# A change to a kernel

A Trainium2 kernel in raw Bass. Each change is traced through the code before it is run; then its result is given, and at the end why.

## The inputs

From the reference program:

~~~python
kernel_name = 'mk_gps_d1_gnn_r16_6e3821'
~~~

The reference program's inputs, by name, type and shape:

~~~text
x: float32 [6250, 256]
src: int32 [106250]
dst: int32 [106250]
edge_attr_64: float32 [106250, 64]
L0_gnn_W: float32 [320, 256]
L0_gnn_b: float32 [256]
L0_gnn_gamma: float32 [256]
L0_gnn_beta: float32 [256]
L0_mix_Wqkv: float32 [1536, 256]
L0_mix_Wout: float32 [256, 512]
L0_mix_bout: float32 [256]
L0_ffn_router_w: float32 [32, 256]
L0_ffn_router_b: float32 [32]
L0_ffn_W1: float32 [32, 256, 64]
L0_ffn_b1: float32 [32, 64]
L0_ffn_W2: float32 [32, 64, 256]
L0_ffn_b2: float32 [32, 256]
~~~

## The kernel

This version passes the check below. Parts that the changes do not touch are left out, as marked.

~~~python
from contextlib import ExitStack
import numpy as np
import concourse.bass as bass
from concourse import mybir
ALU = mybir.AluOpType
ACT = mybir.ActivationFunctionType
AX = mybir.AxisListType
F32 = mybir.dt.float32
F32R = mybir.dt.float32r
I32 = mybir.dt.int32
P = 128
N_NODES = 6250
D = 256
KC = D // P
N_EDGES = 106250
D_EDGE = 64
NT = -(-N_NODES // P)
X_LOADS = [(0, 2), (2, 7)] + [(t, t + 7) for t in range(7, NT, 7)]
# ... lines 19 to 25 stand in the diff
PAIR = GROUPS // 2
TILES = GROUPS * QUADS
GROUP_EDGES = QUADS * P
SUPER_EDGES = GROUPS * GROUP_EDGES
NS = 2 * -(-N_EDGES // (2 * SUPER_EDGES))
# ... lines 31 to 35 left out
RAW_CHUNKS = 5
RAW = RAW_CHUNKS * GROUPS
RAW_GROUP = 8
A_TILES = NT + RAW
RAW_LOADS = [(t, min(t + RAW_GROUP, A_TILES)) for t in range(NT, A_TILES, RAW_GROUP)]
A_LOADS = X_LOADS + RAW_LOADS
# ... lines 42 to 44 left out
KV_UNITS = 2 * NT
KV_AT = 4
CB = 3
CN = NT // CB
C_LAST = NT - CB * (CN - 1)
C_FIRST = NI - CN
STEPS = 2 * QUADS
HEADS = 8
DH = 64
INNER = HEADS * DH
PAIRS = INNER // P
EXPERTS = 32
HID = 64
MEAN, RSTD, NODE = D, D + 1, D + 2
ROW = D + 4
PACK = KC * HID + D + 1
PICK = KC * HID + D
SLOT_TILES = (NT * P + EXPERTS * (P - 1)) // P
PAD_DST = 1 << 20
NO_NODE = 1 << 20
LN_EPS = 1e-5
GNN_EPS = 1e-3
HEAD_EPS = LN_EPS
def program(nc, x, attr, src, dst, base_group, base_row, w_gnn, b_gnn, gamma, beta, wq, wk_t, wv_t,
            wout_t, bout, router_t, router_b, experts, out):
    with ExitStack() as ctx:
        def sb(name, shape, dt=F32):
            return ctx.enter_context(nc.sbuf_tensor(name, shape, dt))
        def sem(name):
            return ctx.enter_context(nc.semaphore(name))
        y_dram = nc.dram_tensor("y_dram", [NT * P, D], F32).ap()
        xt_dram = nc.dram_tensor("xt_dram", [NT, P, D], F32).ap()
        sorted_in = nc.dram_tensor("sorted_in", [SLOT_TILES * P, ROW], F32).ap()
        x_tiles = x.rearrange("(t p) c -> p t c", p=P)
        xt_tiles = xt_dram.rearrange("t p c -> p t c")
        slot_tiles = sorted_in.rearrange("(t p) c -> p t c", p=P)
        y_tiles = y_dram.rearrange("(t p) c -> p t c", p=P)
        banks = ctx.enter_context(nc.psum_tensor("banks", [P, 8, 512], F32))
        acc = sb("acc", [P, NT + 1, D])
        ident = sb("ident", [P, P])
        iota = sb("iota", [P, D])
        eps = sb("eps", [P, 2])
        row = sb("row", [P, 1])
        tri = sb("tri", [P, P])
        ones = sb("ones", [P, P])
        gamma_rows = sb("gamma_rows", [P, D])
        rb_rows = sb("rb_rows", [P, EXPERTS])
        router = sb("router", [P, KC, EXPERTS])
        dst_i = sb("dst_i", [P, NS * TILES], I32)
        src_i = sb("src_i", [P, NS * TILES], I32)
        base_i = sb("base_i", [P, NS * GROUPS], I32)
# ... lines 96 to 104 stand in the diff
        tile_iota_i = sb("tile_iota_i", [P, SLOT_TILES], I32)
        node_rows = sb("node_rows", [P, NT, ROW])
        kv_space = node_rows.rearrange("p t c -> p (t c)")
# ... lines 108 to 116 left out
        wkv = in_rows([KC, 2 * INNER])
# ... lines 118 to 122 left out
        wq_sb = in_rows([PAIRS, D])
# ... lines 124 to 129 left out
        window_work = squares[:, 0:NS * TILES].rearrange("p (s t) -> p s t", t=TILES)
        empty_row = sb("empty_row", [P, ROW])
        tick = sem("tick")
        consts_landed = sem("consts_landed")
        first_landed = sem("first_landed")
# ... lines 135 to 143 stand in the diff
        x_landed = [sem(f"x_landed{h}") for h in range(2)]
        measured = sem("measured")
# ... lines 146 to 153 stand in the diff
        y_made = sem("y_made")
        zeroed = sem("zeroed")
        acc_cleared = sem("acc_cleared")
# ... lines 157 to 159 left out
        node_work = sb("node_work", [P, 4 * C_LAST, D])
        class Buffers:
            mix_xt = node_work[:, 0:C_LAST, :]
            x_rows = node_work[:, C_LAST:2 * C_LAST, :]
            w_mix = sb("w_mix", [P, KC, D])
            stats = sb("c_stats", [P, C_LAST, 6])
            moments = sb("c_moments", [P, C_LAST, 2])
            rstd = sb("c_rstd", [P, C_LAST])
# ... lines 168 to 174 left out
            ones = sb("ones_count", [P, P], F32R)
            bias = sb("bias", [P, D])
            ranks = sb("ranks", [P, C_LAST, EXPERTS])
            work = sb("slot_work", [P, C_LAST, EXPERTS])
            slot_f = sb("slot_f", [P, C_LAST])
            offsets = sb("offsets", [P, 3, EXPERTS])
            after = sb("after", [EXPERTS, 1])
# ... lines 182 to 191 left out
            upto_e = sb("upto_e", [EXPERTS, P])
            lane_rows = sb("lane_rows", [EXPERTS, P])
# ... lines 194 to 199 stand in the diff
        slot_i = sb("slot_i", [P, NT], I32)
        owner = sb("owner", [P, SLOT_TILES])
        b2_rows = sb("b2_rows", [P, D])
        b1_rows = sb("b1_rows", [EXPERTS, HID])
        class Semaphores:
            nodes_landed = sem("nodes_landed")
            rows_landed = sem("node_rows_landed")
            rows_biased = sem("rows_biased")
            rows_added = sem("rows_added")
# ... lines 209 to 213 left out
            inverted = sem("nodes_inverted")
            centred = sem("centred")
            xf_made = sem("xf_made")
            turned = sem("nodes_turned")
# ... lines 218 to 237 left out
        S = Semaphores()
# ... lines 239 to 253 left out
        def region(j, m):
            if m == C_LAST:
                return banks[:, j:j + 1, 0:D]
            return banks[:, 2:3, j * D:(j + 1) * D] if j < 2 else banks[:, 3:4, 0:D]
# ... lines 258 to 288 left out
        def c_load(sp, n, k, m=CB):
# ... lines 290 to 293 left out
        def c_load_rows(sp, n, k, m=CB):
# ... lines 295 to 297 left out
        def c_mix(pe, n, k, tiles, m=CB):
# ... lines 299 to 301 left out
            for j in tiles:
                out_j = flat(region(j, m))
# ... lines 304 to 351 left out
        def c_copy(act, k, part, m=CB):
# ... lines 353 to 364 left out
        def c_moments(dve, n, k, which, m=CB):
# ... lines 366 to 379 left out
        def c_root(act, k, which, m=CB):
            act.wait_ge(S.aggregated, k * 2 + which + 1)
            act.activation(c_buf.rstd[:, 0:m], c_buf.moments[:, 0:m, 1], ACT.Sqrt,
                           bias=eps[:, 1 - which:2 - which]).then_inc(S.rooted, 1)
        def c_invert(dve, k, which, m=CB):
            dve.wait_ge(S.rooted, k * 2 + which + 1)
            dve.reciprocal(c_buf.rstd[:, 0:m], c_buf.rstd[:, 0:m]).then_inc(S.inverted, 1)
            dve.wait_ge(S.inverted, k * 2 + which + 1)
# ... lines 388 to 394 left out
        def c_rows_bias(dve, k, m=CB):
            dve.wait_ge(S.rows_landed, k * 16 + 16)
            dve.tensor_tensor(c_buf.x_rows[:, 0:m, :], c_buf.x_rows[:, 0:m, :], c_buf.bias[:, None, :].to_broadcast([P, m, D]),
                              ALU.add).then_inc(S.rows_biased, 1)
        def c_sum(dve, n, k, m=CB):
# ... lines 400 to 414 stand in the diff
                dve.wait_ge(S.turned, k * 2)
            dve.tensor_copy(c_rows(n, m)[:, :, MEAN], c_buf.moments[:, 0:m, 0])
            dve.tensor_copy(c_rows(n, m)[:, :, RSTD], c_buf.rstd[:, 0:m])
# ... lines 418 to 421 left out
        def c_choose(dve, n, k, m=CB):
# ... lines 423 to 427 left out
            dve.tensor_reduce(best, logits, AX.X, ALU.max).then_inc(S.choosing, 1)
# ... lines 429 to 434 left out
            dve.tensor_reduce(best, choice, AX.X, ALU.max).then_inc(S.choosing, 1)
            dve.wait_ge(S.choosing, k * 3 + 3)
            dve.tensor_tensor(chosen, choice, best[:, :, None].to_broadcast(wide), ALU.is_equal).then_inc(S.chosen, 1)
# ... lines 438 to 443 left out
            def link(ins, i):
                ins.then_inc(S.page_steps, 1)
                dve.wait_ge(S.page_steps, k * 4 + i)
# ... lines 447 to 484 left out
        def c_slots(dve, n, k, m=CB):
            def link(ins, i):
                ins.then_inc(S.slot_steps, 1)
                dve.wait_ge(S.slot_steps, k * 5 + i)
            wide = [P, m, EXPERTS]
            work, ranks = c_buf.work[:, 0:m, :], c_buf.ranks[:, 0:m, :]
# ... lines 491 to 535 left out
        with ExitStack() as ctx_b:
            def sb_b(name, shape, dt=F32):
                return ctx_b.enter_context(nc.sbuf_tensor(name, shape, dt))
            w_edge = sb_b("w_edge", [P, D])
# ... lines 540 to 551 stand in the diff
            w_node = place_mask
            b_rows = window[:, 0, :]
            mask_space = mask.rearrange("p h t w -> p (h t w)")
# ... lines 555 to 562 stand in the diff
                return max(0, lo - 8 + (t - lo) // 2) if t < NT else RAW_STATS + (t - NT) // 2
            def average_at(i):
                lo, hi = A_LOADS[i]
                return max(0, lo - 5) if lo < NT else stats_at(i, hi - 1)
# ... lines 567 to 574 stand in the diff
                return GROUPS if n < NC - QUADS else LAST_GROUPS
            head_var = sb_b("head_var", [P, 2 * HEADS])
            kv_scale = sb_b("kv_scale", [P, HEADS])
            wkv_mean = sb_b("wkv_mean", [P, KC * 2 * HEADS])
# ... lines 579 to 592 left out
            centred_weights = sem("centred_weights")
# ... lines 594 to 597 left out
            heads_rooted = sem("heads_rooted")
# ... lines 599 to 606 left out
            w_mix_made = sem("w_mix_made")
# ... lines 608 to 613 stand in the diff
            FIND_MISSED = C_FIRST * STEPS
            assert MIX_WEIGHTS + 1 < FIND_MISSED
# ... lines 616 to 622 left out
            HALF = RING // 2
# ... lines 624 to 638 left out
            node = sb_b("node", [P, HALF], I32)
            assert C_LAST == 4
            slot_xf = c_buf.xf.rearrange("p (q a) d -> p q a d", a=2)
# ... lines 642 to 648 stand in the diff
            b1_pairs = sb_b("b1_pairs", [P, SLOT_TILES // 2])
            more_f = sb_b("more_f", [P, 1])
            more_i = sb_b("more_i", [P, 1], I32)
# ... lines 652 to 668 left out
            def run_sync(sp, begin, end, done=0):
                def load(i, part, first=False):
                    if not first:
                        sp.wait_ge(result_made, (i + done) * HALF + (part + 1) * LOAD // 2 - HALF)
                    sp.dma_start(slot_rows[:, part * LOAD:(part + 1) * LOAD, :],
                                 slot_tiles[:, bass.ds(i * RING + part * LOAD, LOAD), :]).then_inc(rows_landed[part], 16)
# ... lines 675 to 690 left out
            def run_tensor(pe, begin, end, done=0):
# ... lines 692 to 710 left out
                def second_layer(i, q, first=False):
# ... lines 712 to 714 left out
                    for a in range(2):
                        rows = slice(a * HID, (a + 1) * HID)
                        pe.matmul(banks[:, 4 + q % 2 * 2 + a, 0:D], chosen_rows[rows, q % PICKED, :], b2_split[rows, :], start=True, stop=False)
                    pe.wait_ge(hidden_t_made, (i + done) * HALF + q + 1)
                    for a in range(2):
                        rows = slice(a * HID, (a + 1) * HID)
# ... lines 721 to 739 left out
            def run_scalar(act, begin, end, done=0):
# ... lines 741 to 752 left out
                def relu_hidden(i, q, first=False):
# ... lines 754 to 756 left out
                    act.activation(hidden_t[:, q % 2, :], banks[:, 2 + q % 2, 0:P], ACT.Relu,
                                   bias=b1_pairs[:, bass.ds(i * HALF + q, 1)]).then_inc(hidden_t_made, 1)
# ... lines 759 to 845 left out
            def begin_vector(dve, again):
                steps = 0
                def link(ins):
                    nonlocal steps
                    steps += 1
                    ins.then_inc(d_steps, 1)
                    dve.wait_ge(d_steps, again * 4 + steps)
# ... lines 853 to 858 left out
                for a in range(2):
                    rows = slice(a * HID, (a + 1) * HID)
# ... lines 861 to 865 left out
                for block in range(1, BLOCKS, 2):
                    lanes = slice(block * EXPERTS, (block + 1) * EXPERTS)
                    ins = dve.tensor_tensor(b2_split[lanes, :], b2_rows[lanes, :], b2_split[lanes, :], ALU.subtract)
                ins.then_inc(biases_made, 1)
                if not again:
                    dve.wait_ge(S.turned, 2 * CN)
                    dve.wait_ge(segments_summed, NC)
            with nc.Block(no_gpsimd_drain=True) as block:
                @block.sync
                def _(sp):
                    def load(s):
                        h = s % 2
                        if s >= 2:
                            sp.wait_ge(edge_summed, (s - 1) * QUADS)
                        tiles = attr[:, s:s + 1, :].rearrange("d s (k a ge) -> d (s k) a ge", k=QUADS, a=2)
                        for a in range(2):
                            sp.dma_start(attr_sb[a * D_EDGE:(a + 1) * D_EDGE, h].rearrange("d k g e -> d k (g e)"),
                                         tiles[:, :, a, :]).then_inc(attr_landed[h], 16)
# ... lines 884 to 917 stand in the diff
                    sp.dma_start(rb_rows[:, :], router_b.to_broadcast([P, EXPERTS])).then_inc(consts_landed, 16)
# ... lines 919 to 926 stand in the diff
                        s = supertile_at(n, -5)
# ... lines 928 to 931 left out
                        if n == 0:
                            sp.wait_ge(zeroed, 2)
# ... lines 934 to 950 left out
                def _(pool):
# ... lines 952 to 963 left out
                    def load_x(i):
                        lo, hi = X_LOADS[i]
# ... lines 966 to 1011 left out
                def _(pe):
                    def edge_products(n):
# ... lines 1014 to 1018 left out
                        for g in range(PAIR):
                            for a in range(2):
                                rows = slice(a * D_EDGE, (a + 1) * D_EDGE)
# ... lines 1022 to 1042 left out
                    def keys_values(u):
                        t, part = divmod(u, 2)
# ... lines 1045 to 1051 stand in the diff
                        for k in range(KC):
                            ins = pe.matmul(banks[:, 2 + u % 2, :], kv_xt[:, t % KV, k * P:(k + 1) * P],
                                            wkv[:, k, part * INNER:(part + 1) * INNER], start=(k == 0), stop=(k == KC - 1))
                        ins.then_inc(kv_multiplied, 1)
                    def dots(t):
                        pe.wait_ge(v_scaled, t + 1)
                        for h in range(HEADS):
                            lanes = slice(h % 2 * DH, (h % 2 + 1) * DH)
# ... lines 1060 to 1063 left out
                    def mix_dots():
                        pe.wait_ge(dots_masked, 1)
                        for q in range(PAIRS):
                            ins = pe.matmul(banks[:, 6 + q // 2, (q % 2) * D:(q % 2 + 1) * D], dots_blocks[:, q, :], wo_sb[:, q, :],
                                            start=True, stop=True)
# ... lines 1069 to 1100 stand in the diff
                        multiply(j)
                    pe.wait_ge(w_edge_landed, 32)
                    pe.wait_ge(y_made, A_TILES)
                    edge_products(0)
                    for n in range(NC):
                        if n + 1 < NC:
                            edge_products(n + 1)
                        if n >= SS_LAG:
                            segment_sums(n - SS_LAG)
# ... lines 1110 to 1115 stand in the diff
                        if u >= 5 and u % 2 == 1 and (u - 5) // 2 < NT:
                            dots((u - 5) // 2)
# ... lines 1118 to 1121 left out
                        if n == FIND_MISSED + STEPS:
                            pe.wait_ge(c_ready, 1)
                            pe.matmul(banks[:, 7, P:P + 1], ones[:, :], miss_sum[:, 0:1], start=True, stop=True).then_inc(miss_found, 1)
# ... lines 1125 to 1194 left out
                def _(dve):
                    def add_products(n):
# ... lines 1197 to 1201 left out
                        dve.tensor_tensor(m, m, banks[:, 0:2, :], ALU.add).then_inc(msg_added, 1)
                    def make_mask(s):
                        if s >= 2:
                            dve.wait_ge(segments_summed, (s - 1) * QUADS)
                        dve.tensor_tensor(mask[:, s % 2, :, :], iota[:, None, 0:WINDOW].to_broadcast([P, TILES, WINDOW]),
                                          rel[:, s, :, None].to_broadcast([P, TILES, WINDOW]), ALU.is_equal).then_inc(mask_made, 1)
                    def make_place(s):
                        if s >= 2:
                            dve.wait_ge(placed, s - 1)
                        dve.tensor_scalar(place_mask[:, s % 2, :], iota[:, :], place[:, s:s + 1], None,
                                          ALU.is_equal).then_inc(place_made, 1)
                    def add_blocks(s):
                        block = dve.value_load(block_i[0:1, s:s + 1], min_val=0, max_val=NT - 1)
# ... lines 1215 to 1220 stand in the diff
                        dve.wait_ge(squared, t + 1)
                        if t >= 1:
                            dve.wait_ge(scale_made, t)
                        dve.tensor_reduce(head_var[:, :], squares.rearrange("p (g d) -> p g d", d=DH), AX.X, ALU.add).then_inc(var_summed, 1)
                    def scale_values(t):
                        dve.wait_ge(heads_rooted, t + 1)
                        dve.reciprocal(head_var[:, :], head_var[:, :]).then_inc(heads_inverted, 1)
# ... lines 1228 to 1230 left out
                        dve.tensor_tensor(kv_scale[:, :], head_var[:, 0:HEADS], head_var[:, HEADS:2 * HEADS], ALU.mult).then_inc(scale_made, 1)
# ... lines 1232 to 1235 left out
                        dve.tensor_tensor(scaled_v[:, r, :].rearrange("p (g d) -> p g d", d=DH), kv[:, r, 0:INNER].rearrange("p (g d) -> p g d", d=DH),
                                          kv_scale[:, :, None].to_broadcast([P, HEADS, DH]), ALU.mult).then_inc(v_scaled, 1)
                    steps = 0
                    def link(ins, done=1):
                        nonlocal steps
                        steps += done
                        ins.then_inc(b_steps, 1)
                        dve.wait_ge(b_steps, steps)
                    def mask_dots():
# ... lines 1245 to 1247 left out
                        for h in range(2):
                            lanes = slice(h * DH, (h + 1) * DH)
                            ins = dve.tensor_copy(dots_blocks[lanes, :, lanes], dots_heads[lanes, :, lanes])
                        ins.then_inc(dots_masked, 1)
                    def make_bias():
# ... lines 1253 to 1255 left out
                        for block in range(BLOCKS):
                            lanes = slice(block * EXPERTS, (block + 1) * EXPERTS)
# ... lines 1258 to 1264 left out
                    def find_missed(c):
                        dst_s = dst_i.rearrange("p (s t) -> p s t", t=TILES)
                        wide = [P, NS, TILES]
                        work = window_work
# ... lines 1269 to 1283 left out
                        if c == 5:
# ... lines 1285 to 1291 left out
                            dve.memset(node_rows[:, :, NODE + 1:ROW], 0.0).then_inc(c_ready, 1)
                            dve.wait_ge(c_ready, 1)
                    def stats_of(t):
                        for i, (lo, hi) in enumerate(X_LOADS):
                            if t == lo:
                                dve.wait_ge(x_landed[i % 2], 16 * (i // 2 + 1))
                        for i, (lo, hi) in enumerate(RAW_LOADS):
                            if t == lo:
                                dve.wait_ge(raw_landed[i], 16 * (hi - lo))
                        dve.bn_stats(stats[:, t, :], x_of(t)).then_inc(measured, 1)
                    def average(i):
                        lo, hi = A_LOADS[i]
                        dve.wait_ge(measured, hi)
                        for t in range(lo, hi):
                            ins = dve.bn_aggr(moments[:, t, :], stats[:, t, :])
                        ins.then_inc(averaged, 1)
                    def scale_and_shift(i):
# ... lines 1309 to 1328 stand in the diff
                        average(i)
                        scale_and_shift(i)
                    def prepare(c):
                        if c == 0:
                            dve.wait_ge(consts_made, 7)
                            link(dve.tensor_copy(iota[:, :], iota_i[:, :]))
# ... lines 1335 to 1341 stand in the diff
                                                   base_f[:, :, None, :].to_broadcast([P, NS, QUADS, GROUPS]), ALU.subtract))
                        if c == 3:
                            link(dve.tensor_scalar(block_i[:, :], base_i.rearrange("p (s g) -> p s g", g=GROUPS)[:, :, 0], 7, None,
                                                   ALU.arith_shift_right))
                            link(dve.tensor_copy(block_f[:, :], block_i[:, :]))
                        if c == 4:
                            link(dve.tensor_scalar(block_f[:, :], block_f[:, :], float(NT - 1), 0.0, ALU.min, ALU.max))
# ... lines 1349 to 1364 stand in the diff
                            for t in range(lo, hi):
                                if j == stats_at(i, t):
                                    stats_of(t)
                            if j == average_at(i):
# ... lines 1369 to 1392 stand in the diff
                        s = supertile_at(n, -1)
# ... lines 1394 to 1399 left out
                        if s is not None:
# ... lines 1401 to 1406 stand in the diff
                        if u >= 3 and u % 2 == 1 and (u - 3) // 2 < NT:
# ... lines 1408 to 1481 left out
                def _(act):
                    def silu(n):
                        c = n % RING_CHUNKS
                        act.wait_ge(msg_added, n + 1)
                        act.activation(msg[:, c, :, :], msg[:, c, :, :], ACT.Silu).then_inc(silu_done, 1)
                    def copy_window(s):
                        act.wait_ge(segments_summed, (s + 1) * QUADS)
                        if s >= 2:
                            act.wait_ge(placed, s - 1)
                        act.copy(window[:, s % 2, :], banks[:, 4 + s % 2, 0:D]).then_inc(window_copied, 1)
                    def copy_kv(u):
# ... lines 1493 to 1497 left out
                        act.copy(kv[:, r, part * INNER:(part + 1) * INNER], banks[:, 2 + u % 2, :]).then_inc(kv_copied, 1)
                    def square(t):
                        act.wait_ge(kv_copied, (t + 1) * 2)
                        if t >= 1:
                            act.wait_ge(var_summed, t)
# ... lines 1503 to 1544 stand in the diff
                            if u % 2 == 0:
# ... lines 1546 to 1551 left out
                        if n == MIX_DOTS:
                            act.wait_ge(dots_out_summed, 1)
                            act.copy(dots_out[:, :, :].rearrange("p (b q) d -> p b (q d)", b=2), banks[:, 6:8, :]).then_inc(dots_out_copied, 1)
                        if n == MIX_WEIGHTS:
                            act.wait_ge(w_mix_summed, 1)
                            act.mul(c_buf.w_mix[:, :, :], banks[:, 6, :].rearrange("p (k d) -> p k d", k=KC), 1.0 / N_NODES).then_inc(w_mix_made, 1)
# ... lines 1558 to 1790 left out
~~~

## The check

Each version is built for the chip and then run in the instruction-level simulator with its race detector on. The run must end, and the outputs must be finite and agree with the reference within bounds. A version can fail by a data race, a semaphore race, a deadlock, NaN or inf, wrong values, a read of memory that it has not written, or a refusal by the build. The simulator fills memory that was never written with NaN and refuses most reads of bytes that still belong to an earlier tile.

## Change 1, to the kernel above

~~~diff
--- before.py
+++ after.py
@@ -19,7 +19,7 @@
 assert X_LOADS[-1][1] == NT
 STORE = 4
 STORES = -(-NT // STORE)
-XT_PARTS, Y_PARTS = 3, 3
+Y_PARTS = 5
 WINDOW = 32
 GROUPS = P // WINDOW
 QUADS = 3
@@ -96,9 +96,10 @@
         base_row_i = sb("base_row_i", [P, NS], I32)
         block_i = sb("block_i", [P, NS], I32)
         block_f = sb("block_f", [P, NS])
-        row_node = sb("row_node", [P, NS])
         rel = sb("rel", [P, NS, TILES])
         place = sb("place", [P, NS])
+        x_rstd = sb("x_rstd", [P, NT])
+        head_eps = sb("head_eps", [P, NT])
         miss_sum = sb("miss_sum", [P, 2])
         miss_i = sb("miss_i", [P, 1], I32)
         node_i = sb("node_i", [P, NT], I32)
@@ -135,9 +136,19 @@
         src_landed = sem("src_landed")
         edges_landed = sem("edges_landed")
         consts_made = sem("consts_made")
-        xt_stored = [sem(f"xt_stored{part}") for part in range(XT_PARTS)]
+        XT_PARTS = [(0, 5), (5, 7), (7, 9), (9, 11), (11, STORES)]
+        xt_stored = [sem(f"xt_stored{part}") for part in range(len(XT_PARTS))]
+        def xt_part(m):
+            return [lo <= m < hi for lo, hi in XT_PARTS].index(True)
+        def wait_xt_stored(engine, m):
+            lo, hi = XT_PARTS[xt_part(m)]
+            engine.wait_ge(xt_stored[xt_part(m)], 16 * (hi - lo))
         y_stored = [sem(f"y_stored{part}") for part in range(Y_PARTS)]
-        N_CONSTS = 9
+        N_CONSTS = 7
+        wkv_landed = sem("wkv_landed")
+        w_summed = sem("w_summed")
+        w_centred = sem("w_centred")
+        wkv_summed = sem("wkv_summed")
         def stores_of(part, parts):
             return len(range(part, STORES, parts))
         x_all = node_rows[:, :, 0:D]
@@ -146,8 +157,6 @@
         averaged = sem("averaged")
         rooted = sem("rooted")
         inverted = sem("inverted")
-        scaled = sem("scaled")
-        xn_made = sem("xn_made")
         turned = sem("turned")
         xt_made = sem("xt_made")
         y_summed = sem("y_summed")
@@ -194,6 +203,8 @@
             clean = sb("clean", [P, 1])
             page_iota = sb("page_iota", [P, SLOT_TILES])
             owner_work = sb("owner_work", [P, SLOT_TILES])
+            assert NS <= SLOT_TILES
+            row_node = owner_work[:, 0:NS]
         c_buf = Buffers()
         onehot = sb("onehot", [P, NT, EXPERTS], F32R)
         reversed_iota = sb("reversed_iota", [P, EXPERTS])
@@ -400,15 +411,18 @@
             c_invert(dve, k, 0, m)
             dve.wait_ge(S.centred, k + 1)
             dve.wait_ge(S.mix_summed, k * CB + CB)
+            dve.wait_ge(S.rows_biased, k + 1)
             for j in range(m):
-                tile = node_rows[:, bass.ds(n * CB + j, 1), 0:D]
-                ins = dve.scalar_tensor_tensor(out=tile, in0=tile, scalar=c_buf.rstd[:, j:j + 1], in1=region(j, m),
+                row_j = c_buf.x_rows[:, j:j + 1, :]
+                ins = dve.scalar_tensor_tensor(out=row_j, in0=region(j, m), scalar=x_rstd[:, bass.ds(n * CB + j, 1)], in1=row_j,
                                                op0=ALU.mult, op1=ALU.add)
             ins.then_inc(S.mix_read, 1)
             dve.wait_ge(S.mix_read, k + 1)
-            dve.wait_ge(S.rows_biased, k + 1)
-            rows = node_rows[:, bass.ds(n * CB, m), 0:D]
-            dve.tensor_tensor(rows, rows, c_buf.x_rows[:, 0:m, :], ALU.add).then_inc(S.rows_added, 1)
+            for j in range(m):
+                tile = node_rows[:, bass.ds(n * CB + j, 1), 0:D]
+                ins = dve.scalar_tensor_tensor(out=tile, in0=tile, scalar=c_buf.rstd[:, j:j + 1], in1=c_buf.x_rows[:, j:j + 1, :],
+                                               op0=ALU.mult, op1=ALU.add)
+            ins.then_inc(S.rows_added, 1)
         def c_norm(dve, n, k, m=CB):
             c_invert(dve, k, 1, m)
             if later(k):
@@ -540,12 +554,10 @@
             attr_sb = sb_b("attr_sb", [P, 2, QUADS, PAIR, P])
             msg = sb_b("msg", [P, RING_CHUNKS, GROUPS, D])
             ring = msg.rearrange("p c g d -> p (c g d)")
-            Y_RING, XN_RING, XT_RING = 12, 4, 12
+            Y_RING, XT_RING, Y_BANKS = 20, 16, 6
             WARM_UP = 8
             assert RAW_CHUNKS * GROUPS + Y_RING <= RING_CHUNKS * GROUPS
             y = ring[:, RAW * D:(RAW + Y_RING) * D].rearrange("p (t d) -> p t d", d=D)
-            xn = node_work[:, 0:XN_RING, :]
-            xt = node_work[:, XN_RING:XN_RING + XT_RING, :]
             mask = sb_b("mask", [P, 2, TILES, WINDOW])
             place_mask = sb_b("place_mask", [P, 2, 2 * P])
             window = sb_b("window", [P, 2, D])
@@ -555,8 +567,6 @@
             stats = mask_space[:, 0:A_TILES * 6].rearrange("p (t f) -> p t f", f=6)
             moments = mask_space[:, A_TILES * 6:A_TILES * 8].rearrange("p (t f) -> p t f", f=2)
             rstd = mask_space[:, A_TILES * 8:A_TILES * 9]
-            shift = mask_space[:, A_TILES * 9:A_TILES * 10]
-            RAW_AT = NT + 1 - RAW
             raw_landed = [sem(f"raw_landed{i}") for i in range(len(RAW_LOADS))]
             def stats_at(i, t):
                 lo, hi = A_LOADS[i]
@@ -567,8 +577,13 @@
             def scale_at(i):
                 lo, hi = A_LOADS[i]
                 return lo - 3 if lo < NT else average_at(i) + 2
+            XT_FIRST, XT_EARLY = 5, 5
+            CLEAR_AT = NT + 8
+            assert XT_EARLY + 2 * QUADS >= STORES - 2
             def x_of(t):
-                return x_all[:, t, :] if t < NT else acc[:, RAW_AT + t - NT, :]
+                return x_all[:, t, :] if t < NT else msg[:, (t - NT) // GROUPS, (t - NT) % GROUPS, :]
+            def xt_of(t):
+                return acc[:, t, :] if t < NT else node_work[:, (t - NT) % XT_RING, :]
             def gathers_of(n):
                 if n < RAW_CHUNKS:
                     return 0
@@ -608,6 +623,7 @@
             c_ready = sem("c_ready")
             miss_found = sem("miss_found")
             miss_known = sem("miss_known")
+            CENTRE_QUERIES = KV_UNITS
             MASK_DOTS = KV_UNITS + KV_AT + 5
             MIX_DOTS = MASK_DOTS + 2
             MIX_WEIGHTS = MIX_DOTS + 2
@@ -642,7 +658,7 @@
             slot_xt = c_buf.xf_t.rearrange("p (q a) d -> p q a d", a=2)
             hidden_t = in_ring([2, P])
             result = in_ring([HALF, D])
-            chosen_pairs = sb_b("chosen_pairs", [P, SLOT_TILES // 2])
+            chosen_pairs = c_buf.work.rearrange("p m e -> p (m e)")[:, 0:SLOT_TILES // 2]
             spare = onehot.rearrange("p t e -> p (t e)")
             chosen_rows = spare[:, 0:PICKED * P].rearrange("p (q e) -> p q e", e=P)
             b2_split = spare[:, PICKED * P:PICKED * P + D]
@@ -884,34 +900,36 @@
                     def load_kv(t):
                         if t >= KV:
                             sp.wait_ge(kv_multiplied, (t - KV + 1) * 2)
+                        if t % STORE == 0:
+                            wait_xt_stored(sp, t // STORE)
                         sp.dma_start(kv_xt[:, t % KV:t % KV + 1, :], xt_tiles[:, t:t + 1, :]).then_inc(kv_xt_landed[t % KV], 16)
                     def store_xt(m):
                         lo, hi = m * STORE, min(m * STORE + STORE, NT)
                         sp.wait_ge(xt_made, hi)
-                        sp.dma_start(xt_tiles[:, lo:hi, :], xt[:, lo % XT_RING:lo % XT_RING + hi - lo, :]).then_inc(xt_stored[m % XT_PARTS], 16)
+                        sp.dma_start(xt_tiles[:, lo:hi, :], acc[:, lo:hi, :]).then_inc(xt_stored[xt_part(m)], 16)
                     def store_y(m):
                         lo, hi = m * STORE, min(m * STORE + STORE, NT)
                         sp.wait_ge(y_made, hi)
                         sp.dma_start(y_tiles[:, lo:hi, :], y[:, lo % Y_RING:lo % Y_RING + hi - lo, :]).then_inc(y_stored[m % Y_PARTS], 16)
                     sp.dma_start(w_node[:, :, :], w_gnn[0:D, :].rearrange("(k p) n -> p k n", p=P)).then_inc(first_landed, 16)
                     sp.dma_start(b_rows[:, :], b_gnn.to_broadcast([P, D])).then_inc(first_landed, 16)
-                    for m in range(STORES - 2):
-                        store_xt(m)
+                    for m in range(STORES):
                         store_y(m)
+                        if XT_FIRST <= m < XT_FIRST + XT_EARLY:
+                            store_xt(m - XT_FIRST)
                         if m == STORES // 2:
                             for a in range(2):
                                 sp.dma_start(w_edge[a * D_EDGE:(a + 1) * D_EDGE, :], w_gnn[D:D + D_EDGE, :]).then_inc(w_edge_landed, 16)
                             load(0)
-                    store_xt(STORES - 2)
-                    store_y(STORES - 2)
-                    store_y(STORES - 1)
-                    store_xt(STORES - 1)
-                    sp.wait_ge(xn_made, NT)
+                    sp.wait_ge(measured, NT)
+                    sp.wait_ge(turned, NT)
                     for part in range(Y_PARTS):
                         sp.wait_ge(y_stored[part], 16 * stores_of(part, Y_PARTS))
                     load(1)
-                    sp.dma_start(wkv[:, :, 0:INNER], wv_t.rearrange("(k p) n -> p k n", p=P)).then_inc(consts_landed, 16)
-                    sp.dma_start(wkv[:, :, INNER:2 * INNER], wk_t.rearrange("(k p) n -> p k n", p=P)).then_inc(consts_landed, 16)
+                    sp.dma_start(wkv[:, :, 0:INNER], wv_t.rearrange("(k p) n -> p k n", p=P)).then_inc(wkv_landed, 16)
+                    sp.dma_start(wkv[:, :, INNER:2 * INNER], wk_t.rearrange("(k p) n -> p k n", p=P)).then_inc(wkv_landed, 16)
+                    for m in range(XT_EARLY, STORES):
+                        store_xt(m)
                     sp.dma_start(wq_sb[:, :, :], wq.rearrange("(k p) n -> p k n", p=P)).then_inc(consts_landed, 16)
                     sp.dma_start(wo_sb[:, :, :], wout_t.rearrange("(k p) n -> p k n", p=P)).then_inc(consts_landed, 16)
                     sp.dma_start(gamma_rows[:, :], gamma.to_broadcast([P, D])).then_inc(consts_landed, 16)
@@ -919,8 +937,6 @@
                     sp.dma_start(router[:, :, :], router_t.rearrange("(k p) n -> p k n", p=P)).then_inc(consts_landed, 16)
                     sp.dma_start(beta_rows[:, :], beta.to_broadcast([P, D])).then_inc(consts_landed, 16)
                     sp.dma_start(bout_rows[:, :], bout.to_broadcast([P, D])).then_inc(consts_landed, 16)
-                    for part in range(XT_PARTS):
-                        sp.wait_ge(xt_stored[part], 16 * stores_of(part, XT_PARTS))
                     for t in range(KV):
                         load_kv(t)
                     for n in range(NC):
@@ -1045,7 +1061,6 @@
                         if part == 0:
                             pe.wait_ge(kv_xt_landed[t % KV], (t // KV + 1) * 16)
                         if u == 0:
-                            pe.wait_ge(consts_landed, 16 * N_CONSTS)
                             pe.wait_ge(centred_weights, KC)
                         if u >= 2:
                             pe.wait_ge(kv_copied, u - 1)
@@ -1069,32 +1084,42 @@
                         ins.then_inc(dots_out_summed, 1)
                     def mix_weights():
                         pe.wait_ge(dots_out_copied, 1)
+                        pe.wait_ge(centred_weights, KC + 1)
                         for k in range(KC):
                             for q in range(PAIRS):
                                 ins = pe.matmul(banks[:, 6, k * D:(k + 1) * D], wq_sb[:, q, k * P:(k + 1) * P], dots_out[:, q, :],
                                                 start=(q == 0), stop=(q == PAIRS - 1))
                         ins.then_inc(w_mix_summed, 1)
                     def turn(j):
-                        pe.wait_ge(xn_made, j + 1)
+                        for i, (lo, hi) in enumerate(X_LOADS):
+                            if j == lo:
+                                pe.wait_ge(x_landed[i % 2], 16 * (i // 2 + 1))
+                        for i, (lo, hi) in enumerate(RAW_LOADS):
+                            if j == lo:
+                                pe.wait_ge(raw_landed[i], 16 * (hi - lo))
                         if j >= 2:
                             pe.wait_ge(xt_made, j - 1)
                         for k in range(KC):
-                            ins = pe.transpose(banks[:, j % 2, k * P:(k + 1) * P], xn[:, j % XN_RING, k * P:(k + 1) * P], ident[:, :])
+                            ins = pe.transpose(banks[:, j % 2, k * P:(k + 1) * P], x_of(j)[:, k * P:(k + 1) * P], ident[:, :])
                         ins.then_inc(turned, 1)
                     def multiply(j):
                         pe.wait_ge(xt_made, j + 1)
-                        if j >= 4:
-                            pe.wait_ge(y_made, j - 3)
+                        if j >= Y_BANKS:
+                            pe.wait_ge(y_made, j + 1 - Y_BANKS)
                         for k in range(KC):
-                            ins = pe.matmul(banks[:, 2 + j % 4, 0:D], xt[:, j % XT_RING, k * P:(k + 1) * P], w_node[:, k, :],
+                            ins = pe.matmul(banks[:, 2 + j % Y_BANKS, 0:D], xt_of(j)[:, k * P:(k + 1) * P], w_node[:, k, :],
                                             start=(k == 0), stop=(k == KC - 1))
                         ins.then_inc(y_summed, 1)
                     pe.wait_ge(consts_made, 4)
                     for _ in range(WARM_UP):
                         pe.matmul(banks[:, 6, 0:P], ident[:, :], ident[:, :], start=True, stop=True)
+                    pe.wait_ge(first_landed, 16 * 2)
                     pe.wait_ge(consts_made, 7)
+                    for k in range(KC):
+                        ins = pe.matmul(banks[:, 7, 0:D], ones[:, :], w_node[:, k, :], start=(k == 0), stop=(k == KC - 1))
+                    ins.then_inc(w_summed, 1)
                     turn(0)
-                    pe.wait_ge(first_landed, 16 * 2)
+                    pe.wait_ge(w_centred, 1)
                     for j in range(A_TILES):
                         if j + 1 < A_TILES:
                             turn(j + 1)
@@ -1110,6 +1135,13 @@
                         s = supertile_at(n, PLACE)
                         if s is not None:
                             place_windows(s)
+                        if n == 0:
+                            pe.wait_ge(wkv_landed, 16 * 2)
+                            for part in range(2):
+                                for k in range(KC):
+                                    ins = pe.matmul(banks[:, 2 + part, :], ones[:, :], wkv[:, k, part * INNER:(part + 1) * INNER],
+                                                    start=(k == 0), stop=(k == KC - 1))
+                            ins.then_inc(wkv_summed, 1)
                         u = n - KV_AT
                         if 0 <= u < KV_UNITS:
                             keys_values(u)
@@ -1215,6 +1247,8 @@
                         dve.wait_ge(placed, s + 1)
                         if s >= 1:
                             dve.wait_ge(acc_added, s)
+                        else:
+                            dve.wait_ge(acc_cleared, 2 + STORES)
                         both = acc[:, bass.ds(block, 2), :]
                         dve.tensor_tensor(both, both, banks[:, 4 + s % 2, :].rearrange("p (b d) -> p b d", b=2), ALU.add).then_inc(acc_added, 1)
                     def head_variances(t):
@@ -1309,20 +1343,20 @@
                         lo, hi = A_LOADS[i]
                         dve.wait_ge(rooted, i + 1)
                         dve.reciprocal(rstd[:, lo:hi], rstd[:, lo:hi]).then_inc(inverted, 1)
-                        dve.wait_ge(inverted, i + 1)
-                        dve.scalar_tensor_tensor(out=shift[:, lo:hi], in0=moments[:, lo:hi, 0], scalar=-1.0, in1=rstd[:, lo:hi],
-                                                 op0=ALU.mult, op1=ALU.mult).then_inc(scaled, 1)
-                    def add_bias(j):
+                    def scale_and_bias(j):
                         dve.wait_ge(y_summed, j + 1)
+                        for i, (lo, hi) in enumerate(A_LOADS):
+                            if j == lo:
+                                dve.wait_ge(inverted, i + 1)
                         if NT > j >= Y_RING and j % STORE == 0:
-                            dve.wait_ge(y_stored[j // STORE % Y_PARTS], 16 * (j // Y_RING))
-                        out_j = y[:, j % Y_RING, :] if j < NT else msg[:, (j - NT) // GROUPS, (j - NT) % GROUPS, :]
-                        dve.tensor_tensor(out_j, banks[:, 2 + j % 4, 0:D], b_rows, ALU.add).then_inc(y_made, 1)
-                    def clear_acc(lo, hi):
-                        dve.memset(acc[:, lo:hi, :], 0.0).then_inc(acc_cleared, 1)
-                    CLEARED = 12
-                    for t in range(0, CLEARED, 4):
-                        clear_acc(t, t + 4)
+                            m = (j - Y_RING) // STORE
+                            dve.wait_ge(y_stored[m % Y_PARTS], 16 * (m // Y_PARTS + 1))
+                        out_j = y[:, j % Y_RING, :] if j < NT else x_of(j)
+                        dve.scalar_tensor_tensor(out=out_j, in0=banks[:, 2 + j % Y_BANKS, 0:D], scalar=rstd[:, j:j + 1], in1=b_rows,
+                                                 op0=ALU.mult, op1=ALU.add).then_inc(y_made, 1)
+                    dve.wait_ge(w_summed, 1)
+                    dve.scalar_tensor_tensor(out=w_node[:, :, :], in0=banks[:, 7:8, 0:D].to_broadcast([P, KC, D]), scalar=-1.0 / D,
+                                             in1=w_node[:, :, :], op0=ALU.mult, op1=ALU.add).then_inc(w_centred, 1)
                     for i in range(2):
                         for t in range(*X_LOADS[i]):
                             stats_of(t)
@@ -1335,7 +1369,7 @@
                             link(dve.tensor_copy(row[:, :], row_i[:, :]))
                         if c == 1:
                             dve.wait_ge(edges_landed, 16 * (2 + GROUPS))
-                            dve.wait_ge(xn_made, NT)
+                            dve.wait_ge(turned, NT)
                             link(dve.tensor_copy(base_f[:, :, :], base_i.rearrange("p (s g) -> p s g", g=GROUPS)))
                         if c == 2:
                             link(dve.tensor_tensor(rel.rearrange("p s (k g) -> p s k g", g=GROUPS), dst_i.rearrange("p (s k g) -> p s k g", k=QUADS, g=GROUPS),
@@ -1349,16 +1383,18 @@
                             link(dve.tensor_copy(block_i[:, :], block_f[:, :]))
                         if c == 5:
                             link(dve.tensor_scalar(block_f[:, :], block_f[:, :], float(P), None, ALU.mult))
-                            link(dve.tensor_copy(row_node[:, :], base_row_i[:, :]))
+                            link(dve.tensor_copy(c_buf.row_node[:, :], base_row_i[:, :]))
                         if c in (6, 7):
                             for g in range((c - 6) * 2, (c - 6) * 2 + 2):
                                 lanes = slice(g * WINDOW, (g + 1) * WINDOW)
-                                ins = dve.tensor_scalar(row_node[lanes, :], row_node[lanes, :], row[lanes, :], float(-g * WINDOW), ALU.add, ALU.add)
+                                ins = dve.tensor_scalar(c_buf.row_node[lanes, :], c_buf.row_node[lanes, :], row[lanes, :], float(-g * WINDOW), ALU.add, ALU.add)
                             link(ins)
                         if c == 8:
-                            link(dve.tensor_tensor(place[:, :], row_node[:, :], block_f[:, :], ALU.subtract))
-                    assert RAW >= 10
-                    dve.wait_ge(first_landed, 16 * 2)
+                            link(dve.tensor_tensor(place[:, :], c_buf.row_node[:, :], block_f[:, :], ALU.subtract))
+                        if c == 9:
+                            dve.tensor_copy(x_rstd[:, :], rstd[:, 0:NT])
+                            link(dve.tensor_scalar(head_eps[:, :], moments[:, 0:NT, 1], LN_EPS, HEAD_EPS, ALU.add, ALU.mult))
+                    assert RAW >= 11
                     for j in range(A_TILES + 1):
                         for i in range(2, len(A_LOADS)):
                             lo, hi = A_LOADS[i]
@@ -1369,24 +1405,29 @@
                                 average(i)
                             if j == scale_at(i):
                                 scale_and_shift(i)
-                        if CLEARED + j < RAW_AT:
-                            clear_acc(CLEARED + j, CLEARED + j + 1)
                         if j >= 1:
-                            add_bias(j - 1)
+                            scale_and_bias(j - 1)
                         if j >= NT + 1:
-                            clear_acc(RAW_AT + j - 1 - NT, RAW_AT + j - NT)
                             prepare(j - NT - 1)
-                    dve.wait_ge(acc_cleared, 2 + CLEARED // 4 + NT + 1 - CLEARED)
                     def centre_weights(c):
                         k, part = divmod(c, 2)
                         w_heads = wkv[:, k, :].rearrange("p (h d) -> p h d", d=DH)
                         mean = wkv_mean[:, k * 2 * HEADS:(k + 1) * 2 * HEADS]
                         if part == 0:
-                            dve.wait_ge(consts_landed, 16 * N_CONSTS)
+                            dve.wait_ge(wkv_summed, 1)
+                            w_k = wkv[:, k, :].rearrange("p (b n) -> p b n", b=2)
+                            link(dve.scalar_tensor_tensor(out=w_k, in0=banks[:, 2:4, :], scalar=-1.0 / D, in1=w_k, op0=ALU.mult, op1=ALU.add))
                             link(dve.tensor_reduce(mean, w_heads, AX.X, ALU.add))
                         else:
                             link(dve.tensor_scalar(mean, mean, 1.0 / DH, None, ALU.mult))
                             dve.tensor_tensor(w_heads, w_heads, mean[:, :, None].to_broadcast([P, 2 * HEADS, DH]), ALU.subtract).then_inc(centred_weights, 1)
+                    def centre_queries():
+                        mean = wkv_mean[:, 0:PAIRS]
+                        dve.wait_ge(consts_landed, 16 * N_CONSTS)
+                        link(dve.tensor_reduce(mean, wq_sb[:, :, :], AX.X, ALU.add))
+                        link(dve.tensor_scalar(mean, mean, 1.0 / D, None, ALU.mult))
+                        dve.tensor_tensor(wq_sb[:, :, :], wq_sb[:, :, :], mean[:, :, None].to_broadcast([P, PAIRS, D]),
+                                          ALU.subtract).then_inc(centred_weights, 1)
                     make_mask(0)
                     for n in range(NC):
                         add_products(n)
@@ -1401,6 +1442,8 @@
                             add_blocks(s)
                         if n < 2 * KC:
                             centre_weights(n)
+                        if n == CENTRE_QUERIES:
+                            centre_queries()
                         u = n - KV_AT
                         if u >= 4 and u % 2 == 0 and (u - 4) // 2 < NT:
                             scale_values((u - 4) // 2)
@@ -1503,42 +1546,39 @@
                         act.activation(squares[:, :], kv[:, t % KV, :], ACT.Square).then_inc(squared, 1)
                     def root(t):
                         act.wait_ge(var_summed, t + 1)
-                        act.activation(head_var[:, :], head_var[:, :], ACT.Sqrt, bias=eps[:, 0:1], scale=1.0 / DH).then_inc(heads_rooted, 1)
-                    def group_of(j):
-                        return [lo <= j < hi for lo, hi in A_LOADS].index(True)
+                        act.activation(head_var[:, :], head_var[:, :], ACT.Sqrt, bias=head_eps[:, t:t + 1], scale=1.0 / DH).then_inc(heads_rooted, 1)
                     def root_of(i):
                         lo, hi = A_LOADS[i]
                         act.wait_ge(averaged, i + 1)
                         act.activation(rstd[:, lo:hi], moments[:, lo:hi, 1], ACT.Sqrt, bias=eps[:, 0:1]).then_inc(rooted, 1)
-                    def normalize(j):
-                        act.wait_ge(scaled, group_of(j) + 1)
-                        if j >= XN_RING:
-                            act.wait_ge(turned, j + 1 - XN_RING)
-                        act.activation(xn[:, j % XN_RING, :], x_of(j), ACT.Identity, bias=shift[:, j:j + 1],
-                                       scale=rstd[:, j:j + 1]).then_inc(xn_made, 1)
                     def copy_turned(j):
                         act.wait_ge(turned, j + 1)
-                        if j >= XT_RING:
-                            if j % STORE == 0 and j - XT_RING < NT:
-                                act.wait_ge(xt_stored[j // STORE % XT_PARTS], 16 * (j // XT_RING))
+                        if j >= NT + XT_RING:
                             act.wait_ge(y_summed, j + 1 - XT_RING)
-                        act.copy(xt[:, j % XT_RING, :], banks[:, j % 2, 0:D]).then_inc(xt_made, 1)
+                        act.copy(xt_of(j), banks[:, j % 2, 0:D]).then_inc(xt_made, 1)
+                    def clear_acc(m):
+                        lo, hi = m * STORE, min(m * STORE + STORE, NT)
+                        wait_xt_stored(act, m)
+                        act.wait_ge(y_summed, hi)
+                        hi = hi if hi < NT else NT + 1
+                        act.copy(acc[:, lo:hi, :], empty_row[:, None, 0:D].to_broadcast([P, hi - lo, D])).then_inc(acc_cleared, 1)
                     act.wait_ge(consts_made, 3)
                     act.activation(kv_scale[:, 0:2], eps[:, :], ACT.Sqrt, bias=eps[:, 0:1])
                     act.wait_ge(consts_made, 7)
-                    root_of(0)
-                    normalize(0)
-                    normalize(1)
-                    root_of(1)
+                    act.wait_ge(zeroed, 2)
                     for j in range(A_TILES):
                         copy_turned(j)
+                        if j < 2:
+                            root_of(j)
                         for i in range(2, len(A_LOADS)):
                             if j == scale_at(i) - 1:
                                 root_of(i)
-                        if j + 2 < A_TILES:
-                            normalize(j + 2)
+                        if 0 <= j - CLEAR_AT < XT_EARLY:
+                            clear_acc(j - CLEAR_AT)
                     for n in range(NC):
                         silu(n)
+                        for m in range(XT_EARLY + 2 * n, min(XT_EARLY + 2 * n + 2, STORES)):
+                            clear_acc(m)
                         u = n - KV_AT
                         if 1 <= u < KV_UNITS + 1:
                             copy_kv(u - 1)
~~~

### Trace

1. Hunks in order.
- `Y_PARTS` becomes 5; the global `XT_PARTS` goes.
- `row_node` becomes a view of `owner_work`; `x_rstd` and `head_eps` are new.
- `xt_stored` has five unequal parts; `N_CONSTS` is 7; `wkv_landed`, `w_summed`, `w_centred` and `wkv_summed` are new; `scaled` and `xn_made` go.
- `c_sum` scales the mix by `x_rstd` and adds into `x_rows` first.
- `Y_RING` 20, `XT_RING` 16, `Y_BANKS` 6; `xn` and `shift` go; xt lives in `acc` for node tiles and in `node_work` for raw tiles; raw rows live in `msg`.
- `chosen_pairs` becomes a view of `c_buf.work`.
- SP reorders its stores; PE transposes raw x, sums the columns of `w_node` and `wkv`; DVE centres the weights and scales y; ACT clears `acc`.

2. Sizes. NT = 49, STORES = 13, NS = 70, RAW = 20, A_TILES = 69, SLOT_TILES = 80, C_LAST = 4. `row_node` needs 70 of 80 columns. `chosen_pairs` needs 40 of 4*32 = 128. `node_work` has 16 tiles, equal to `XT_RING`. SBUF trades 280 + 160 bytes for 2 * 196 per partition, so there is no growth. `RAW_CHUNKS * GROUPS + Y_RING <= RING_CHUNKS * GROUPS` asks 40 tiles; `RING_CHUNKS` is not printed.

3. Is the algebra kept? Bank 7 holds column sums of `w_node` over both k, and `w_node - sum/D` gives x@w minus mean times column sum. Then `rstd[:, j:j+1]` times that plus `b_rows` is the old y. For heads, raw x leaves k and v larger by sqrt(var + eps); `(var + LN_EPS) * HEAD_EPS` under the root cancels this if `eps[:, 0]` is LN_EPS, whose fill is not printed. `wq` rows are centred over D, and `x_rstd` multiplies the mix in `c_sum`. The formula is equivalent.

4. Weight centring order. PE waits `first_landed` 32, sums into bank 7 and raises `w_summed`. DVE waits it, reads bank 7 and writes `w_node`. PE waits `w_centred` before any multiply, so bank 7 (first used at j = 5) is free. The removed DVE wait on `first_landed` also guarded `b_rows`; `w_summed` follows PE's own wait on both loads, which covers it. operand mix is one PSUM input and one SBUF input; on the chip two PSUM inputs would be misread. Whether `ones` is filled within `consts_made` 7 is in left-out lines.

5. Could the start deadlock? PE does `turn(0)` before waiting for `w_centred`. ACT copies tile 0 and then runs `root_of(0)`, which needs `averaged` 1. DVE gives that after `w_centred`, with no need of PE. For `root_of(1)` ACT first needs turned 2: `turn(1)` follows `w_centred`. At j = 6 PE wants `y_made` 1, by which time rooted 2 has come. Middle group lo = 7: DVE at j = 4 wants rooted 3, ACT issues it after copy 3, and PE's `turn(3)` needs only xt_made 2. No cycle.

6. Y banks: j = 6 writes bank 2 again after `y_made` 1; j = 68 uses bank 4 after `y_made` 63. Transposes stay in banks 0 and 1. No overlap.

7. y ring. j = 20 waits part 0 at 16; j = 40 waits m = 5, part 0 at 32; j = 48 waits m = 7, part 2 at 32. Store m + 5 on the same semaphore needs y tiles that waited for store m, so increments cannot mix. Raw tiles j >= 49 are written in place over `x_of(j)` after `y_summed` j + 1, which follows the transpose; DVE's `inverted` wait follows `bn_stats`.

8. xt storage. Node tiles go once each to `acc`. Raw tile 65 reuses slot 0 after `y_summed` 50, which means tile 49 was multiplied. Last tile 68 waits 53, tile 52. Closed.

9. Is `acc` cleared while a store reads it? `wait_xt_stored` asks the full total of a part: 80 for stores 0..4, then 32 each. This respects the Trainium skill's DMA page, which says intermediate counts on a shared semaphore show nothing about which bytes landed. The clear also waits `y_summed` hi. Last: m = 12 clears 48..49 by the `NT + 1` adjustment. Counts: 5 early and 8 for n = 0..3 give 13; DVE waits 2 + 13 for s = 0. The old total was 2 + 3 + 18 + 20 = 43, so the extra 2 come from left-out lines.

10. Does clearing block anything for ever? At j = 57 ACT waits store 4, issued after `store_y(9)`, needing `y_made` 40, reachable with 57 tiles copied. In the chunk loop clears 5..12 need SP past `measured` 49, `turned` 49 and the y stores; none waits on the chunk loop, and `load(1)` has no wait. ACT's clear at n = 3 follows silu(3), needing `msg_added` 4. `add_blocks(0)` cannot finish its `placed` wait before all three quads are summed and copied; its exact slot is unprinted, but with the lags it comes after `add_products(3)`. ACT's new `zeroed` wait depends on a producer not shown.

11. x area reuse. `wkv` overwrites `node_rows` after `turned` 49 and `measured` 49, the two readers of `x_all`; `prepare(1)` waits `turned` as well. The `xn_made` removals are thus replaced. PE's new `x_landed` waits copy the thresholds of `stats_of`; the load pacing is not printed.

12. `wkv` sums: banks 2 and 3 at n = 0, after `y_made` 69. DVE reads them at c = 0 and c = 2, before `centred_weights` 2; u = 0 waits that at n = 4 before rewriting bank 2. `centre_queries` at n = 98 waits seven loads (wq, wo, gamma, rb, router, beta, bout = 7), and `mix_weights` waits KC + 1 = 3 at n = 111. Counts agree.

13. `x_rstd` and `head_eps` are written at `prepare(9)`, j = 59 of 69, before `make_mask(1)` overwrites columns 384..767 of the shared space. `make_mask(0)` takes columns 0..383, stats only.

14. `c_sum`: `rows_biased` is now waited before the in-place write; `mix_read` orders the second loop's read of `x_rows`; `rows_added` comes after the last read of both. The register-offset scalar `x_rstd[:, bass.ds(...)]` resembles the ACT bias `b1_pairs[:, bass.ds(...)]`.

15. xt loads: `load_kv` waits a part at each t % 4 == 0, up to m = 12, so the DRAM read is ordered behind its stores.

16. Weighing. No fault follows from printed lines. The riskiest new access is the ACT clear of `acc` behind the xt stores, closed by `wait_xt_stored(act, m)` and `act.wait_ge(y_summed, hi)`. Remaining doubt lies in unseen lines: `zeroed`, `RING_CHUNKS`, `ones` and the reuse of `c_buf.work`. The forecast is a pass.

Verdict before the run: it passes the check (chance of passing: 73 in 100).

### Result

The version passed the check. It also gave the right result on a Trainium2 chip.

## Why change 1 passed

A near version failed with a semaphore race:

~~~text
SemaphoreRace: DVE (I-8782) waits for semaphore $109 y_stored0 >= 16, which can be met by SP (I-55) (incremented it to 16) and also by SP (I-61) (incremented it to 32): on hardware the wait may pass after either.
~~~

From that version to this one:

~~~diff
--- before.py
+++ after.py
@@ -20,5 +20,5 @@
 STORE = 4
 STORES = -(-NT // STORE)
-XT_PARTS, Y_PARTS = 3, 3
+Y_PARTS = 5
 WINDOW = 32
 GROUPS = P // WINDOW
@@ -137,5 +137,11 @@
         edges_landed = sem("edges_landed")
         consts_made = sem("consts_made")
-        xt_stored = [sem(f"xt_stored{part}") for part in range(XT_PARTS)]
+        XT_PARTS = [(0, 5), (5, 7), (7, 9), (9, 11), (11, STORES)]
+        xt_stored = [sem(f"xt_stored{part}") for part in range(len(XT_PARTS))]
+        def xt_part(m):
+            return [lo <= m < hi for lo, hi in XT_PARTS].index(True)
+        def wait_xt_stored(engine, m):
+            lo, hi = XT_PARTS[xt_part(m)]
+            engine.wait_ge(xt_stored[xt_part(m)], 16 * (hi - lo))
         y_stored = [sem(f"y_stored{part}") for part in range(Y_PARTS)]
         N_CONSTS = 7
@@ -896,11 +902,10 @@
                             sp.wait_ge(kv_multiplied, (t - KV + 1) * 2)
                         if t % STORE == 0:
-                            m = t // STORE
-                            sp.wait_ge(xt_stored[m % XT_PARTS], 16 * (m // XT_PARTS + 1))
+                            wait_xt_stored(sp, t // STORE)
                         sp.dma_start(kv_xt[:, t % KV:t % KV + 1, :], xt_tiles[:, t:t + 1, :]).then_inc(kv_xt_landed[t % KV], 16)
                     def store_xt(m):
                         lo, hi = m * STORE, min(m * STORE + STORE, NT)
                         sp.wait_ge(xt_made, hi)
-                        sp.dma_start(xt_tiles[:, lo:hi, :], acc[:, lo:hi, :]).then_inc(xt_stored[m % XT_PARTS], 16)
+                        sp.dma_start(xt_tiles[:, lo:hi, :], acc[:, lo:hi, :]).then_inc(xt_stored[xt_part(m)], 16)
                     def store_y(m):
                         lo, hi = m * STORE, min(m * STORE + STORE, NT)
@@ -1554,5 +1559,5 @@
                     def clear_acc(m):
                         lo, hi = m * STORE, min(m * STORE + STORE, NT)
-                        act.wait_ge(xt_stored[m % XT_PARTS], 16 * (m // XT_PARTS + 1))
+                        wait_xt_stored(act, m)
                         act.wait_ge(y_summed, hi)
                         hi = hi if hi < NT else NT + 1
~~~

The easiest place to break was the y ring. Growing `Y_RING` to 20 makes five four-tile slots, and `scale_and_bias` reuses a slot after `dve.wait_ge(y_stored[m % Y_PARTS], 16 * (m // Y_PARTS + 1))`. `Y_PARTS = 5` keeps it exact. At j = 20 the wait is on part 0 >= 16. The next store there, m = 5, needs `y_made` 24, and y tile 20 is made only after that wait. The original kernel had the same match: ring 12, three parts.

The near version kept three parts with ring 20. Stores 0 and 3 then share `y_stored0`. Store 3 needs only `y_made` 16, while DVE waits after 20 tiles, so both can be in flight. That fits the message: `y_stored0 >= 16` met by I-55 or I-61, likely stores 0 and 3.

The deciding rule comes from the message, and the Trainium skill's DMA page agrees: two DMAs in flight on one semaphore can fill each other's count, so `y` could be overwritten while still being read (not run on a chip).

The xt stores had the same weakness: three parts and partial thresholds in `clear_acc` and `load_kv` (not named by the message). `wait_xt_stored` now asks a part's full total, 80 or 32.

The trace in hindsight. The forecast was right. Step 7 decided it: store m + 5 on one semaphore needs tiles made after the wait for store m, the condition that the near version broke. Step 9 closed the xt twin through full totals, 80 and then 32.

Left-out lines carried the fill of `eps` (step 3), that of `ones` (step 4), the slot of `add_blocks(0)` and the producer of `zeroed` (step 10), the load pacing (step 11) and, in steps 2 and 16, `RING_CHUNKS` and the reuse of `c_buf.work`. The pass in the simulator and the right result on the chip settle that none of these broke the tested run. Neither shows the unseen lines themselves.

To carry over. When a ring fed to DMA stores is resized while its stores rotate over several semaphores, check that the next store on a semaphore cannot be issued until the wait for the earlier one has passed, or until all the increments which that wait counts have arrived; otherwise wait only for the full total of the stores that share it.
